# A change to a kernel

A Trainium2 kernel in raw Bass. Each change is traced through the code before it is run; then its result is given, and at the end why.

## The inputs

From the reference program:

~~~python
kernel_name = 'mk_gnn_preln_d4_gnn_r8_c96fd2'
~~~

The reference program's inputs, by name, type and shape:

~~~text
x: float32 [12500, 96]
src: int32 [200000]
dst: int32 [200000]
edge_attr_96: float32 [200000, 96]
L0_gnn_W0: float32 [2, 96, 96]
L0_gnn_b0: float32 [2, 96]
L0_gnn_W1: float32 [2, 96, 96]
L0_gnn_b1: float32 [2, 96]
L0_gnn_W2: float32 [2, 192, 96]
L0_gnn_b2: float32 [2, 96]
L1_gnn_W: float32 [96, 96]
L1_gnn_b: float32 [96]
L2_gnn_W1: float32 [96, 96]
L2_gnn_b1: float32 [96]
L2_gnn_W2: float32 [96, 96]
L2_gnn_b2: float32 [96]
L2_gnn_W3: float32 [96, 96]
L2_gnn_b3: float32 [96]
L3_gnn_Wm1: float32 [192, 96]
L3_gnn_bm1: float32 [96]
L3_gnn_Wm2: float32 [96, 96]
L3_gnn_bm2: float32 [96]
L3_gnn_Wu1: float32 [192, 96]
L3_gnn_bu1: float32 [96]
L3_gnn_Wu2: float32 [96, 96]
L3_gnn_bu2: float32 [96]
~~~

## The kernel

This version passes the check below. Parts that the changes do not touch are left out, as marked.

~~~python
from contextlib import ExitStack
import concourse.bass as bass
from concourse import mybir
F32 = mybir.dt.float32
I32 = mybir.dt.int32
I16 = mybir.dt.int16
F16 = mybir.dt.float16
BF16 = mybir.dt.bfloat16
FP8 = mybir.dt.float8e4
U8 = mybir.dt.uint8
ALU = mybir.AluOpType
ACT = mybir.ActivationFunctionType
AX = mybir.AxisListType.X
N, D = 12500, 96
E = 200000
NT = 98
NPAD = NT * 128
P = 128
TPG = 8
GE = P * TPG
GROUPS = -(-E // GE)
LAST = E - GE
MASKED = (GROUPS * GE - E) // TPG
TAIL = (GROUPS - 1) * GE
TAIL_TILES, TAIL_ROWS = -(-(E - TAIL) // P), (E - TAIL) % P
SHORT = 16 * (TPG - TAIL_TILES)
TAIL_WHOLE = TAIL + (E - TAIL) // P * P
WIN = 128
EXTRA = (N - 1) // WIN
SPLIT = 55
DB = 57
DG = 113
HEAD, SKIP = DB - SPLIT, DG - 108
GG = GROUPS - DG
DT = DG * TPG
TURNS, SLOTS, SIDE = 11, 8, 5
AC = 7
# ... lines 38 to 40 left out
FAR = -1.0e6
# ... lines 42 to 55 left out
CLEAR_AT = (0, 6400, 7957, 9514, 11071, N + WIN)
CONSTANTS = 8 + len(CLEAR_AT) - 1
PREPARE_AT = {32 * c - 22: c for c in range(1, BATCHES)}
SETUP_FD = 8
SETUP_ROWS = SETUP_FD + 7
SETUP_T = SETUP_ROWS + 2 + BATCHES + 2
# ... lines 62 to 75 stand in the diff
LISTS_AT = {1 + 3 * n: n for n in range(12)}
TURN_BATCH_AT = {32 * c - 21 + (FIRST_GROUP_QUAD - 32 * c + 24) % 5 + 5 * n: (c, n) for c in range(1, BATCHES) for n in range(2)}
LEAD = 5
PW, PQ = 3 * D + 2, 3 * D
TURN_AT = 3
HALVES, UNITS = 2, 2 * TURNS
UNIT_AT = 4
# ... lines 83 to 101 stand in the diff
       "clr": (0, 1, 1, 0, 0, 0, 1), "xc": (1, 1, 2, 1, 0, 0, 1), "sq": (1, 1, 2, 1, 0, 0, 1),
       "var": (1, 1, 2, 1, 0, 0, 1), "sd": (1, 1, 2, 1, 0, 0, 1), "read": (0, 1, 1, 1, 1, 1, 1),
       "chain": (3, 3, 7, 5, 1, 1, 6), "h": (1,) * 7, "hi": (1,) * 7, "r1": (1,) * 7, "mid": (1,) * 7, "lo": (1,) * 7, "tab": (1,) * 7, "par": (0, 1, 1, 1, 1, 1, 0),
       "tr": (0, 0, 0, 1, 1, 1, 1), "ev": (0, 0, 0, 1, 1, 1, 1), "pq": (0,) * 6 + (1,), "pqc": (0,) * 6 + (1,),
       "xl": (0, 0, 1, 1, 0, 0, 1), "res": (0, 0, 1, 1, 0, 0, 1), "ht": (0,) * 6 + (1,), "q": (0,) * 6 + (1,)}
def build(nc, t, out):
    ctx = ExitStack()
    with ctx:
        def sb(name, shape, dt=F32):
            return ctx.enter_context(nc.sbuf_tensor(name, shape, dt))
# ... lines 112 to 121 left out
        newparts = [nc.dram_tensor(f"newparts{k}", (P, NT * PQ), BF16, kind="Internal").ap() for k in range(2)]
        part_rows = [parts.rearrange("p (j q) -> (p j) q", q=PQ) for parts in newparts]
# ... lines 124 to 130 left out
        REL = sb("REL", [P, (GROUPS + 1) * TPG])
# ... lines 132 to 147 left out
        GP = [place.bitcast(BF16).rearrange("p (i q) -> p i q", i=TPG) for place in (
# ... lines 149 to 154 left out
        BLK = [work[:, k:k + (NT + 1) * WIN // 4].bitcast(FP8) for k in (2048, 8232)]
        OH = [work[:, k * TPG * WIN:(k + 1) * TPG * WIN].rearrange("p (i w) -> p i w", i=TPG) for k in range(2)]
        OHB = [work[:, k * TPG * WIN // 2:(k + 1) * TPG * WIN // 2].bitcast(BF16).rearrange("p (i w) -> p i w", i=TPG)
# ... lines 158 to 181 left out
        PCOL = sb("PCOL", [P, 1])
        START = sb("START", [P, GROUPS])
# ... lines 184 to 187 left out
        XI = sb("XI", [1, 3 * P], I32)
# ... lines 189 to 223 left out
        BASE_I, LAST_I = rowi[:, :], work[0:1, 7456:7456 + GROUPS].bitcast(I32)
        C_ROW, CX_ROW, BASE_F, NE_ROW = (rowf[:, k * GROUPS:(k + 1) * GROUPS] for k in range(4))
# ... lines 226 to 230 left out
        w_m1 = wt(8, D, 2)
        w_m2 = wt(10)
        w_u1 = [wt(11, D), wt(12, D)]
# ... lines 234 to 239 stand in the diff
        s_x = sem("s_x")
        s_w = sem("s_w")
        s_const = sem("s_const")
# ... lines 243 to 248 left out
        R = {name: sem(f"r_{name}") for name in PER if PER[name][1]}
# ... lines 250 to 255 left out
        p_ld = [sem(f"p_ld{m}") for m in range(AC)]
# ... lines 257 to 274 left out
        e_rows = [sem(f"e_rows{k}") for k in range(PLACE)]
        f_oh, f_sum, f_acc = (sem(n) for n in ("f_oh", "f_sum", "f_acc"))
        f_cp, f_turn = sem("f_cp"), sem("f_turn")
        g_cp, g_turn, s_parts = sem("g_cp"), sem("g_turn"), sem("s_parts")
        s_src = sem("s_src")
        f_rows = [sem(f"f_rows{k}") for k in range(PLACE)]
# ... lines 281 to 286 left out
        d_mm = sem("d_mm")
        d_cp = sem("d_cp")
        d_turn = sem("d_turn")
        d_add = sem("d_add")
# ... lines 291 to 295 left out
        TURN_B, PRE_B, OUT_B = (4, 3), ((5, 6), (2, 3)), (1, 7)
        EWIN = PS[0:D, OUT_B[0], 4 * D:4 * D + WIN]
        PLACES = PS[:, 7, 4 * D:4 * D + WIN]
# ... lines 299 to 307 left out
        def at(s, name, phase):
            return 0 if s is R else UNITS * sum(PER[name][:phase])
# ... lines 310 to 319 left out
        def tiles(half, u):
            if half == 0:
                return u * 5, 5, u * 2
# ... lines 323 to 333 stand in the diff
            return 4 if not isinstance(f, int) or f < FOURS else NT % 4
        def u3(ap, n):
            return ap[:, 0:n * D].rearrange("p (j f) -> p j f", f=D)
        def apart(phase, half, u):
            return phase > 0 and half == 1 and isinstance(u, int) and u == TURNS - 1
        def beside_last(half, u):
            return half == 1 and isinstance(u, int) and u == TURNS - 2
        def stat(s, name, phase, half, u, part):
            if isinstance(u, int) and u == TURNS - 1 and PER[name][phase] == 2:
# ... lines 343 to 365 left out
        def load(eng, etype, ap, hi):
            return nc.values_load(ap, engines=[etype], min_val=0, max_val=hi,
                                  skip_runtime_bounds_check_because=NONE)
        block = ctx.enter_context(nc.Block())
        ET = mybir.EngineType
        @block.sync
        def _(sp):
# ... lines 373 to 375 left out
            sp.dma_start(BASE_I[:, 0:GROUPS - 1], d2[:, :, 0], allow_slow_non_contiguous=True).then_inc(s_rows, 16)
            sp.dma_start(LAST_I[:, 0:GROUPS - 1], d2[:, :, GE - 1], allow_slow_non_contiguous=True).then_inc(s_rows, 16)
            first = (GROUPS - 1) * GE
# ... lines 379 to 412 left out
            for k, name in enumerate(("L2_gnn_b1", "L2_gnn_b2", "L2_gnn_b3")):
                sp.dma_start(b_l2[k], row(t[name]).to_broadcast([P, D])).then_inc(s_w, 16)
            for name, dst in (("dst", REL[:, :].bitcast(I32)), ("src", SRC[:, :])):
# ... lines 416 to 427 left out
                sp.dma_start(tail[:, TAIL_TILES:TPG],
                             t[name][0:P * (TPG - TAIL_TILES)].rearrange("(p i) -> p i", p=P)).then_inc(s_edges, 16)
            def load_pieces(d, b0, m, n):
                sp.wait_ge(d_mm, d * AC + (b0 * AC + m + n))
                sp.nop(nofuse=True)
                sp.dma_start(AB_BYTES[:, m * ACW:(m + n) * ACW], amat_rows[bass.ds(d * P, P), m * ACW:(m + n) * ACW]
                             ).then_inc(d_ld[m], 16)
            def load_block(d, b0):
                for m, n in LOADS:
                    load_pieces(d, b0, m, n)
            def load_parts(a, pieces):
                for m in pieces:
                    w = NT // AC * PQ
                    sp.dma_start(PARTS[:, m * w:(m + 1) * w], newparts[a % 2][:, m * w:(m + 1) * w]).then_inc(p_ld[m], 16)
            def new_parts(a):
                with sp.If(fast > 0):
                    for k in range(2):
# ... lines 445 to 456 stand in the diff
                    load_parts(a, (3, 6))
                with sp.Else():
# ... lines 459 to 462 left out
                    load_parts(a, range(AC))
            sp.wait_ge(s_ready, 1)
            n_extra = load(sp, ET.SP, NX[0:1, 0:1], EXTRA)
# ... lines 466 to 476 left out
            fast = load(sp, ET.SP, FAST[0:1, 0:1], 1)
            new_parts(1)
            with sp.If(fast > 0):
                sp.wait_ge(f_acc, 2 + GG)
                sp.wait_ge(d_add, 1 + DB)
# ... lines 482 to 488 left out
                         ).then_inc(s_deg, 16)
            for a in range(1, 6):
# ... lines 491 to 498 stand in the diff
            def attributes(row):
                return t["edge_attr_96"][bass.ds(row, GE), :].rearrange("(p i) f -> p (i f)", i=TPG)
            def table_window(g, k, reused=True):
                if reused:
                    sp.wait_ge(e_pre, g * 2 - 6)
                base = load(sp, ET.SP, BASE_I[0:1, bass.ds(g, 1)], N - 1)
                sp.dma_start(QW[:, k, :], qtable[bass.ds(base, WIN), :]).then_inc(e_q[k], 16)
            def edge_loads(g, row, k):
                sp.wait_ge(e_sum, g + 1)
                if isinstance(g, int) and g == GROUPS - 1:
                    whole, rest = t["edge_attr_96"][TAIL:TAIL_WHOLE, :], t["edge_attr_96"][TAIL_WHOLE:E, :]
                    sp.dma_start(ATTR[k % 2][:, 0:(TAIL_TILES - 1) * D].rearrange("p (i f) -> p i f", f=D),
                                 whole.rearrange("(i p) f -> p i f", p=P)).then_inc(e_attr[k % 2], 16)
                    sp.dma_start(ATTR[k % 2][0:TAIL_ROWS, (TAIL_TILES - 1) * D:TAIL_TILES * D], rest
# ... lines 513 to 526 left out
            def turned_rows(f):
                n = fours(f)
                sp.dma_start(HT[:, 0:n * P], hturned[:, bass.ds(f * (4 * P), n * P)]).then_inc(z_ht, 16)
                sp.dma_start(XF[:, 0:n * D], xres[:, bass.ds(f * (4 * D), n * D)]).then_inc(z_xl, 16)
# ... lines 531 to 569 left out
            with sp.Else():
                edge_network(False)
                with sp.If(n_extra > 0):
                    sp.wait_ge(e_acc, 2 + GROUPS)
                    with sp.Fori(0, EXTRA) as j:
                        sp.wait_ge(x_acc, j + (6 * EXTRA + 1))
                        base = load(sp, ET.SP, XI[0:1, bass.ds(j + P, 1)], N - 1)
                        row = load(sp, ET.SP, XI[0:1, bass.ds(j + 2 * P, 1)], LAST)
                        sp.dma_start(ATTR[0], attributes(row)).then_inc(x_ld, 16)
                        sp.dma_start(QW[:, 0, :], qtable[bass.ds(base, WIN), :]).then_inc(x_ld, 16)
# ... lines 580 to 586 left out
            sp.dma_start(out[N - N % P:N, :], HF[0:N % P, D:2 * D]).then_inc(z_st, 16)
            sp.wait_ge(z_st, 16 * (FOURS + 3))
        @block.gpsimd
        def _(pool):
            pool.memset(QW[:, :, :], 0.0).then_inc(s_const, 1)
            pool.memset(ones[:, :], 1.0).then_inc(s_const, 1)
            pool.iota(IOI[:, 0:MW], pattern=[[1, MW]], base=0, channel_multiplier=0).then_inc(s_const, 1)
            pool.iota(IOI[:, MW:MW + 1], pattern=[[1, 1]], base=0, channel_multiplier=1).then_inc(s_const, 1)
# ... lines 595 to 598 left out
            pool.affine_select(out=ident[:, :], in_=ident[:, :], compare_op=ALU.not_equal, fill=1.0,
                               base=0, pattern=[[-1, P]], channel_multiplier=1).then_inc(s_const, 1)
# ... lines 601 to 615 left out
            def gather(a, k, i, landed):
                pool.indirect_dma_start(G[:, k, i, 0:D], None, table_rows[a % 2],
                                        bass.IndirectOffsetOnAxis(ap=IDX[:, k, i:i + 1], axis=0)).then_inc(landed, 16)
            def group(a, k, when, idx, landed):
                pool.wait_ge(idx, when)
                pool.nop(nofuse=True)
                for i in range(TPG):
                    gather(a, k, i, landed)
            def extras(a):
                with pool.If(n_extra > 0):
                    with pool.Fori(0, EXTRA) as j:
                        group(a, 0, j + (a * EXTRA + 1), x_idx, x_rows[a // 4])
            def first_tile(g, i):
# ... lines 629 to 648 stand in the diff
                window_rows(1)
                pool.wait_ge(s_parts, 16 * UNITS)
                pool.wait_ge(s_src, 7)
                c = 2
                for g in range(GG):
# ... lines 654 to 656 left out
                    for i in range(tiles_of(g, GG)):
                        rows_of(0, g, i)
            def all_groups(a):
                with pool.Fori(0, GROUPS // 2) as i:
# ... lines 661 to 663 left out
            def aggregation(a):
# ... lines 665 to 667 left out
                with pool.If(fast > 0):
                    if a == 1:
                        for k in range(2):
# ... lines 671 to 678 stand in the diff
                    pool.nop(nofuse=True)
                    all_groups(a)
            def edge_network():
                pool.wait_ge(S["tab"], 16 * done(S, "tab", 6))
                pool.nop(nofuse=True)
                for g in range(GROUPS):
                    if g >= PLACE:
                        pool.wait_ge(e_pre, 2 * (g - PLACE + 1))
                    for n in range(tiles_of(g, GROUPS)):
                        gather_tile(6, g % PLACE, g * TPG + n, n, e_rows[g % PLACE])
# ... lines 689 to 692 left out
            with pool.If(fast == 0):
                pool.wait_ge(f_sum, 2 + GG)
# ... lines 695 to 703 left out
        def _(act):
            def load_in(v):
# ... lines 706 to 710 left out
                if whole_tiles < n:
                    act.dma_start(XIN[v % 4][0:N % P, whole_tiles * D:(whole_tiles + 1) * D],
                                 t["x"][N - N % P:N, :]).then_inc(n_xt, 16)
# ... lines 714 to 765 left out
            def store_rows(s, phase, half, u):
# ... lines 767 to 772 left out
                act.dma_start(tables[phase % 2][:, bass.ds(t0 * D, n * D)], h[:, 0:n * D]).then_inc(s["tab"], 16)
                if PHASES[phase] in ("l0b", "l1", "l2c"):
                    act.dma_start(xres[:, bass.ds(t0 * D, n * D)], xl[:, 0:n * D]).then_inc(s["res"], 16)
# ... lines 776 to 805 left out
            def evict(phase, half, u):
# ... lines 807 to 822 left out
                if PHASES[phase] == "l2c":
                    act.wait_ge(S["ev"], this(S, "ev", phase, v))
                    act.dma_start(hturned[:, bass.ds(t0 * P, n * P)], hts[0:D, 0:n * P]).then_inc(S["ht"], 16)
            def load_x(phase, half, u, first=False):
# ... lines 827 to 833 left out
                if PHASES[phase] != "l0b":
                    act.dma_start(xl[:, 0:n * D], xres[:, bass.ds(t0 * D, n * D)]).then_inc(loaded, 16)
# ... lines 836 to 839 left out
                if cut:
                    act.dma_start(xl[0:N % P, 2 * D:3 * D], src[N - N % P:N, :]).then_inc(n_xt, 16)
# ... lines 842 to 941 left out
            def place_quad(q):
# ... lines 943 to 947 left out
                if q % QUADS == 0 and b >= 2:
                    act.wait_ge(d_mm, AC * b)
                    act.wait_ge(a_st[b % 2], 16 * (b // 2))
                    act.wait_ge(b_chk, 2 * b - 3)
                blocks = BLK[(b + 1) % 2].rearrange("p (j k) -> p j k", k=WIN)
# ... lines 953 to 958 left out
            def first_pass():
                at_r = {0: (0, stage_clear), 1: (0, copy_turned_parts), 4: (0, square), 6: (0, root),
                        8: (0, rows_and_first), 10: (0, second_part), 12: (0, store_parts)}
                for q in range(DB * QUADS):
# ... lines 963 to 966 left out
                    for half, r0 in enumerate((6, 22)):
                        if r == r0 and half == 0:
                            act.wait_ge(d_add, 1 + HEAD + SIDE * i)
                        if r == r0 and half == 1:
                            act.wait_ge(f_acc, 2 + SLOTS * i + UNIT_AT - SKIP)
                        if r - r0 in at_r:
                            at_r[r - r0][1](S, 1, half, i - 1)
                act.wait_ge(d_add, 1 + DB)
                act.wait_ge(f_acc, 2 + GG)
# ... lines 976 to 983 left out
            def nodes(s, phase):
                with act.Fori(0, TURNS - 1) as u:
                    for half in range(HALVES):
                        unit(s, phase, half, u)
                last_x(phase)
                last_units(s, phase)
# ... lines 990 to 1004 stand in the diff
                act.activation(DINV[:, :], DEG[:, :], ACT.Sqrt).then_inc(s_rt, 1)
            def index(g, k, when, used, done, first=0):
                act.wait_ge(used, when)
                act.nop(nofuse=True)
                act.activation(IDX[:, k, :], SRC[:, bass.ds(g * TPG + first * TPG, TPG)], ACT.Copy).then_inc(done, 1)
            def indices(a):
                with act.Fori(0, GROUPS // 2) as i:
                    for k in range(2):
                        index(i * 2 + k, k, i * 2 + (a * GROUPS + k + 1), a_sum, a_idx)
            def copy_turned(when, turned, done):
                act.wait_ge(turned, when)
# ... lines 1016 to 1046 left out
            def extras(a):
                with act.If(n_extra > 0):
# ... lines 1049 to 1052 left out
                    with act.Fori(0, EXTRA) as j:
# ... lines 1054 to 1056 left out
                        act.activation(IDX[:, 0, :], SRC[:, bass.ds(g * TPG, TPG)], ACT.Copy).then_inc(x_idx, 1)
# ... lines 1058 to 1070 left out
            with act.If(fast == 0):
                act.wait_ge(f_sum, 2 + GG)
# ... lines 1073 to 1080 left out
            for a in range(1, 6):
                if a == 1:
                    for k in range(2):
                        act.wait_ge(a_st[k], 16 * ((DB + 1 - k) // 2))
# ... lines 1085 to 1108 left out
        def _(dve):
# ... lines 1110 to 1119 left out
            def link(ins):
                steps[0] += 1
                ins.then_inc(s_dv, 1)
                dve.wait_ge(s_dv, steps[0])
            stt = dve.scalar_tensor_tensor
            top, none, ok, mdeg = (okrow[:, k:k + 1] for k in range(4))
# ... lines 1126 to 1198 left out
            def weights():
                dve.wait_ge(s_pe, 4)
                link(dve.tensor_copy(WTR[0:D, :, 0:D + 1], PS[0:D, 3, 0:4 * P].rearrange("f (c k) -> f c k", c=4)[:, :, 0:D + 1]))
                assert steps[0] == SETUP_TURNED
# ... lines 1203 to 1209 left out
                link(dve.memset(MRING[:, :, MW:MW + 1], 1.0))
            def guards():
                link(dve.tensor_scalar(top, BASE_F[:, DG:DG + 1], float(DB * WIN), None, ALU.is_lt))
# ... lines 1213 to 1220 stand in the diff
                link(dve.tensor_reduce(on_time, NE_ROW[:, 0:ends_n], AX, ALU.min))
                link(dve.tensor_scalar(on_time, on_time, float(4 * WIN), None, ALU.is_ge))
                link(dve.tensor_tensor(ok, ok, on_time, ALU.mult))
                g1 = DG + SLOTS + UNIT_AT - SKIP
                link(stt(out=NE_ROW[:, 0:TURNS - 1], in0=IOF[0:1, 0:TURNS - 1], scalar=-float(4 * WIN),
                         in1=BASE_F[:, g1:g1 + (TURNS - 2) * SLOTS + 1:SLOTS], op0=ALU.mult, op1=ALU.add))
                link(dve.tensor_reduce(on_time, NE_ROW[:, 0:TURNS - 1], AX, ALU.min))
                link(dve.tensor_scalar(on_time, on_time, float((SPLIT + 4) * WIN), None, ALU.is_ge))
                link(dve.tensor_tensor(ok, ok, on_time, ALU.mult))
# ... lines 1230 to 1233 left out
            def edge_lists():
                dve.wait_ge(s_edges, 16 * 12)
                link(dve.tensor_copy(REL[:, :], REL[:, :].bitcast(I32)))
                link(dve.tensor_scalar(REL[:, :], REL[:, :], PCOL[:, 0:1], None, ALU.add))
            def edge_places():
                every = REL[:, 0:GROUPS * TPG].rearrange("p (g i) -> p g i", i=TPG)
                link(dve.tensor_tensor(every, every, START[:, :].unsqueeze(2).to_broadcast([P, GROUPS, TPG]), ALU.subtract))
            def edge_masks():
                general, tail = (REL[:, n * TPG:(n + 1) * TPG] for n in (GROUPS, GROUPS - 1))
                link(dve.tensor_scalar(general, general, START[:, GROUPS - 1:GROUPS], None, ALU.subtract))
# ... lines 1244 to 1249 stand in the diff
                if phase and isinstance(v, int) and v == UNITS - 1:
                    own, first = (r_last, 0) if s is R else (n_last, sum(PER["chain"][1:phase]))
                    ins.then_inc(own, 1)
                    dve.wait_ge(own, first + n[0])
                    return
                first = 0 if s is R else at(s, "chain", phase) - sum(PER["chain"][1:phase])
                ins.then_inc(s["chain"], 1)
                dve.wait_ge(s["chain"], v * PER["chain"][phase] + (first + n[0]))
            def centred(s, phase, half, u, n, src):
# ... lines 1259 to 1261 left out
                then(s, phase, v, n, dve.tensor_scalar(mean, mean, -1.0 / D, None, ALU.mult))
# ... lines 1263 to 1310 left out
            def finish(s, phase, half, u, n, part=0):
# ... lines 1312 to 1319 left out
                if name == "l0a":
                    h_free(s, phase, half, u)
                    dve.tensor_tensor(rows, prod, per_node(inv, size), ALU.mult).then_inc(s["h"], 1)
# ... lines 1323 to 1325 left out
                if name == "l0b" and part == 0:
                    dve.tensor_tensor(xc, prod, per_node(inv, size), ALU.mult).then_inc(s["read"], 1)
# ... lines 1328 to 1336 left out
                dve.scalar_tensor_tensor(out=rows, in0=xc, scalar=0.0,
                                         in1=per_node(dinv if name in ("l2a", "l2b") else inv, size),
                                         op0=ALU.max, op1=ALU.mult).then_inc(s["h"], 1)
# ... lines 1340 to 1346 left out
            def rest(s, phase, half, u):
# ... lines 1348 to 1350 left out
                dve.tensor_tensor(u3(bufs[1] if phase else RIN, size), u3(bufs[6 if PHASES[phase] == "l2c" else 2], size),
                                  parts_of(phase, half, u)[0], ALU.subtract).then_inc(s["r1"], 1)
            def third_part(s, phase, half, u):
# ... lines 1354 to 1357 left out
                dve.tensor_tensor(parts[2], u3(left, size), parts[1], ALU.subtract).then_inc(s["lo"], 1)
# ... lines 1359 to 1509 left out
            def one_hot(dst, rel, places=PLACES):
                return dve.tensor_tensor(dst, places.unsqueeze(1).to_broadcast([P, TPG, WIN]),
                                         rel.unsqueeze(2).to_broadcast([P, TPG, WIN]), ALU.is_equal)
# ... lines 1513 to 1515 left out
            def messages(k, v, outs, done, first=0):
                for b in range(2):
                    dve.wait_ge(outs, v + (b + 1 + first))
                    dve.tensor_tensor(MSG[:, 4 * b:4 * b + 4, :],
                                      PS[:, OUT_B[b], 0:4 * D].rearrange("p (i f) -> p i f", f=D),
                                      ATTR[k][:, 4 * b * D:4 * (b + 1) * D].rearrange("p (i f) -> p i f", f=D),
                                      ALU.mult).then_inc(done, 1)
# ... lines 1523 to 1527 left out
            def make(g, k, when, used, done, first=0, places=PLACES, tiles_of=OH):
                dve.wait_ge(used, when)
                one_hot(tiles_of[k], REL[:, bass.ds(g * TPG + first * TPG, TPG)], places).then_inc(done, 1)
            def add(g, k, v, sums, accs, rows, net=False, first=0, dense=None, accumulated=None):
                base = load(dve, ET.DVE, BASE_I[0:1, bass.ds(g + first, 1)], N - 1)
                dve.wait_ge(sums, v + 3)
                dve.wait_ge(accs, v + 2 if accumulated is None else accumulated)
                if dense is not None:
                    dve.wait_ge(d_add, dense)
                accumulate(rows, base, EWIN if net else PS[0:rows, k, 0:WIN]).then_inc(accs, 1)
            def extras(a, rows, net=False):
                with dve.If(n_extra > 0):
                    with dve.Fori(0, EXTRA) as j:
                        v = j + (a * EXTRA + 1)
                        g = load(dve, ET.DVE, XI[0:1, bass.ds(j, 1)], GROUPS)
                        base = load(dve, ET.DVE, XI[0:1, bass.ds(j + P, 1)], N - 1)
                        dve.wait_ge(x_acc, v)
                        dve.tensor_scalar(XREL[:, :], REL[:, bass.ds(g * TPG, TPG)], SHIFT[:, bass.ds(j, 1)], None,
                                          ALU.subtract).then_inc(x_sub, 1)
                        dve.wait_ge(x_sub, v)
                        one_hot(OH[0], XREL[:, :]).then_inc(x_oh, 1)
                        if net:
                            dve.wait_ge(x_ld, j * 32 + 32)
                            messages(0, j * 2, x_out, x_msg)
                        dve.wait_ge(x_sum, v)
# ... lines 1553 to 1559 stand in the diff
                    dve.tensor_reduce(tile[:, 0:D], PS[:, bank, 0:3 * D].rearrange("p (m f) -> p f m", m=3), AX,
                                      ALU.add).then_inc(d_cp, 1)
                def add_block(d, windows):
                    block_cols = AGG[0:D, block_nodes(d):block_nodes(d) + WIN]
                    dve.wait_ge(d_turn, d + (b0 + 1))
                    dve.wait_ge(f_acc, windows + (g0 + 2))
                    dve.wait_ge(d_add, d + (b0 + 1))
# ... lines 1567 to 1610 stand in the diff
                chains = {}
                def sum_parts(d):
                    tile = DSB[d % 3]
                    dve.wait_ge(d_mm, (d + 2) * AC)
                    dve.tensor_reduce(tile[:, 0:D], PS[:, 2 + d % 2, 0:3 * D].rearrange("p (m f) -> p f m", m=3), AX,
                                      ALU.add)
                    dve.tensor_copy(tile[:, D:D + 1], PS[:, 2 + d % 2, 3 * D:3 * D + 1]).then_inc(d_cp, 1)
                def add_block(d):
                    block_cols = AGG[0:rows, block_nodes(d):block_nodes(d) + WIN]
                    dve.wait_ge(d_turn, d + 1)
                    dve.wait_ge(f_acc, added["groups"] + 2)
                    dve.wait_ge(d_add, d + 1)
                    dve.tensor_tensor(block_cols, block_cols, PS[0:rows, 2 + d % 2, 3 * P:4 * P], ALU.add
                                      ).then_inc(d_add, 1)
                    added["blocks"] += 1
                def sum_group(g):
                    dve.wait_ge(f_sum, g + 3)
# ... lines 1628 to 1694 left out
            def can_be_fast():
                dve.wait_ge(b_chk, 2 * DB)
# ... lines 1697 to 1716 left out
            def all_groups(a, rows):
                g0 = a * GROUPS
# ... lines 1719 to 1737 left out
            def edge_network(units):
# ... lines 1739 to 1756 left out
                dve.tensor_copy(ESTART, START[:, :]).then_inc(e_places, 1)
# ... lines 1758 to 1784 left out
                dve.tensor_tensor(MSG[:, 0:TAIL_TILES, :],
                                  PS[:, OUT_B[0], 0:TAIL_TILES * D].rearrange("p (i f) -> p i f", f=D),
                                  ATTR[1][:, 0:TAIL_TILES * D].rearrange("p (i f) -> p i f", f=D),
                                  ALU.mult).then_inc(e_msg, 1)
# ... lines 1789 to 1800 left out
            with dve.If(fast == 0):
                dve.wait_ge(f_sum, 2 + GG)
# ... lines 1803 to 1826 left out
        def _(pe):
# ... lines 1828 to 1841 left out
            pe.matmul(PS[:, 1, 0:GROUPS], ones[0:1, :], BASE_F, start=True, stop=True).then_inc(s_pe, 1)
# ... lines 1843 to 1848 left out
            pe.wait_ge(s_dv, SETUP_TURNED)
# ... lines 1850 to 1939 left out
            def window_sums(k, rows, done, place=None):
                place = k if place is None else place
# ... lines 1942 to 1950 left out
            def first_layer(k, q, done, tiles_in=TPG):
                for b in range(-(-tiles_in // 4)):
                    bank, n = PRE_B[k][b], min(tiles_in - 4 * b, 4)
# ... lines 1954 to 1960 left out
            def edge_out(v, rel, done, tiles_in=TPG):
                for b in range(-(-tiles_in // 4)):
                    pe.wait_ge(rel, v + (b + 1))
# ... lines 1964 to 1973 left out
            def group(k, v, landed, rows_sem, oh, sums, accs, rows):
                pe.wait_ge(oh, v + 1)
                pe.wait_ge(rows_sem, landed)
                pe.wait_ge(accs, v + 1)
                window_sums(k, rows, sums)
            def all_groups(a, rows):
                with pe.Fori(0, GROUPS // 2) as i:
# ... lines 1981 to 1983 left out
                with pe.If(n_extra > 0):
                    pe.wait_ge(a_acc, 2 + (a + 1) * GROUPS)
                    with pe.Fori(0, EXTRA) as j:
                        pe.wait_ge(x_oh, j + (a * EXTRA + 1))
# ... lines 1988 to 2016 stand in the diff
                        j = m * piece_tiles + jj
                        last = pe.matmul(PS[:, dense_bank(d), 0:PQ], AB[m][:, jj * WIN:(jj + 1) * WIN].bitcast(FP8),
                                         PARTS[:, j * PQ:j * PQ + PQ], start=(j == 0), stop=(j == NT - 1))
                    last.then_inc(d_mm, 1)
                def turn_sums(d):
                    pe.wait_ge(d_cp, d + (b0 + 1))
# ... lines 2023 to 2063 stand in the diff
                    if w % 4 == 0:
                        pe.wait_ge(b_oh, w // 4 + 1)
                    if w >= 3:
# ... lines 2067 to 2070 left out
                def turn_batch(c, n, groups=0):
# ... lines 2072 to 2074 left out
                    pe.wait_ge(f_acc, groups + 2)
                    turned["batches"] += 1
                    values = LOWS if n == 0 else RB[:, P:2 * P]
# ... lines 2078 to 2084 stand in the diff
                    for i in range(n):
                        last = pe.matmul(PS[:, 0, 0:PQ + 1], OHB[g % 2][:, i, :], GP0[:, g % 2, i, 0:PQ + 1],
                                         start=(i == 0), stop=(i == n - 1))
                    last.then_inc(f_sum, 1)
# ... lines 2089 to 2091 left out
                def turn_sums(d):
                    pe.wait_ge(d_cp, d + 1)
                    pe.transpose(PS[0:D + 1, 2 + d % 2, 3 * P:4 * P], DSB[d % 3], ident[:, :]).then_inc(d_turn, 1)
                def beside(q):
                    d, k = divmod(q, QUADS)
# ... lines 2097 to 2117 left out
                for d in range(DB):
                    pe.wait_ge(b_ev, WPB * (d + 1))
                    if d >= 2:
                        pe.wait_ge(d_add, d)
                    w = 0
                    for j in range(NT):
# ... lines 2124 to 2131 left out
                        if j % (NT // AC) == NT // AC - 1:
                            last.then_inc(d_mm, 1)
# ... lines 2134 to 2137 left out
                pe.wait_ge(d_add, 1 + DB)
                pe.wait_ge(s_ones, 1)
                last_units(S, 1)
            def edge_network(units):
                def hidden_layer(g, k, quad):
                    pe.wait_ge(e_oht, g + 1)
                    pe.wait_ge(e_q[k % 4], quad * 16 + (k // 4 + 1) * 16)
                    short = SHORT if isinstance(g, int) and g == GROUPS - 1 else 0
                    pe.wait_ge(e_rows[k % 4], quad * (16 * TPG) + ((k // 4 + 1) * 16 * TPG - short))
                    first_layer(k % 2, k % 4, e_pre, tiles_of(g))
                def tiles_of(g):
                    return TAIL_TILES if isinstance(g, int) and g == GROUPS - 1 else TPG
# ... lines 2150 to 2249 left out
~~~

## The check

Each version is built for the chip and then run in the instruction-level simulator with its race detector on. The run must end, and the outputs must be finite and agree with the reference within bounds. A version can fail by a data race, a semaphore race, a deadlock, NaN or inf, wrong values, a read of memory that it has not written, or a refusal by the build. The simulator fills memory that was never written with NaN and refuses most reads of bytes that still belong to an earlier tile.

## Change 1, to the kernel above

~~~diff
--- before.py
+++ after.py
@@ -62,14 +62,25 @@
 SETUP_EXTRA = SETUP_T + 3 + 18 + 4
 SETUP_ROWI = SETUP_EXTRA + 2 + 6
 SETUP_TURNED = SETUP_ROWI + 1
-SETUP_DONE = SETUP_TURNED + 6 + 3 + 3 + 2 + 4 + 4 + 2 + 7
+SETUP_DONE = SETUP_TURNED + 6 + 3 + 3 + 2 + 4 + 4 + 2 + 7 + 2 * 8
 COUNTED = SETUP_DONE + 4
 DEGREES = COUNTED + 5 + 3
-PIECES_FIRST, PIECES_TENTHS = 10, 48
-def pieces_before(t):
-    if t <= SKIP:
+DENSE = (57, 55, 57, 57, 57, 54)
+FROM = [0 if n == DB else HEAD for n in DENSE]
+FIRST_OF = [2 * n - 1 for n in DENSE]
+GATHERED = [GROUPS - g for g in FIRST_OF]
+BEGIN = [g - 108 for g in FIRST_OF]
+DENSE_0 = [sum(DENSE[:a]) for a in range(7)]
+GATHERED_0 = [sum(GATHERED[:a]) for a in range(7)]
+SPLITS = sorted(set(DENSE) - {DB})
+MASKS = 2
+PIECES_FIRST, PIECES_HUNDREDTHS = 10, {57: 480, 55: 442, 54: 424}
+def pieces_before(a, t):
+    if t <= BEGIN[a]:
         return 0
-    return min(DB * AC, PIECES_FIRST + (t - 1 - SKIP) * PIECES_TENTHS // 10)
+    return min(DENSE[a] * AC, PIECES_FIRST + (t - 1 - BEGIN[a]) * PIECES_HUNDREDTHS[DENSE[a]] // 100)
+def slots_of(a):
+    return range(min(0, BEGIN[a]), TURNS * SLOTS)
 PLACE = 4
 FIRST_QUAD = HEAD * QUADS
 FIRST_GROUP_QUAD = FIRST_QUAD + 5 * SKIP
@@ -83,19 +94,19 @@
 LATE = 3
 FOURS = NT // 4
 UT = 5
-def unit_slots():
+def unit_slots(a):
     slots, free = {}, 0
     for u in range(TURNS - 1):
-        done = (HEAD + SIDE * (u + 1)) * AC + TURN_AT + 1
-        first = max(free, next(t for t in range(TURNS * SLOTS) if pieces_before(t + 1) >= done))
+        done = (HEAD - FROM[a] + SIDE * (u + 1)) * AC + TURN_AT + 1
+        first = max(free, next(t for t in range(TURNS * SLOTS) if pieces_before(a, t + 1) >= done))
         second = max(first + 4, (u + 1) * SLOTS + UNIT_AT)
         slots[0, u], slots[1, u] = first, second
         free = second + 3
     return slots
-UNIT_SLOTS = unit_slots()
-def units_in(t):
-    return [(half, u, t - UNIT_SLOTS[half, u]) for u in range(TURNS - 1) for half in range(HALVES)
-            if 0 <= t - UNIT_SLOTS[half, u] < 4]
+UNIT_SLOTS = [unit_slots(a) for a in range(6)]
+def units_in(a, t):
+    return [(half, u, t - UNIT_SLOTS[a][half, u]) for u in range(TURNS - 1) for half in range(HALVES)
+            if 0 <= t - UNIT_SLOTS[a][half, u] < 4]
 PHASES = ("in", "l0a", "l0b", "l1", "l2a", "l2b", "l2c")
 PRODUCT_AFTER = {"l0b": 1, "l1": 1, "l2a": 1, "l2b": 1, "l2c": 0}
 PER = {"uns": (0, 1, 1, 0, 0, 0, 0), "ags": (0, 1, 1, 1, 1, 1, 1), "hts": (0, 1, 1, 0, 0, 0, 0), "out": (0, 1, 1, 1, 1, 1, 1),
@@ -234,6 +245,8 @@
         w_u2 = wt(13)
         b_l2 = [wt(14 + k, P) for k in range(3)]
         bcols = sb("bcols", [D, 2])
+        MASKED_REL = sb("MASKED_REL", [P, len(SPLITS), MASKS * TPG])
+        BELOW = sb("BELOW", [P, MASKS, TPG])
         PS = ctx.enter_context(nc.psum_tensor("PS", [P, 8, 512], F32))
         s_edges = sem("s_edges")
         s_rows = sem("s_rows")
@@ -323,11 +336,12 @@
             return u * 4 + SPLIT, 3 if isinstance(u, int) and u == TURNS - 1 else 4, u * 2 + 1
         def block_nodes(d):
             return (d + SPLIT if d < HEAD else d - HEAD) * WIN
-        def place_of(g):
-            return (g + SKIP) % PLACE
-        def landed(g, passes=0):
-            every = -(-(GG - g % PLACE) // PLACE)
-            return (passes * every + g // PLACE + 1) * 16 * TPG
+        def place_of(a, g):
+            return (g + BEGIN[a]) % PLACE
+        def landed(a, g):
+            place = place_of(a, g)
+            earlier = sum(place_of(b, n) == place for b in range(a) for n in range(GATHERED[b]))
+            return (earlier + g // PLACE + 1) * 16 * TPG
         def rows_dram(ap, t0, n):
             return ap[bass.ds(t0 * P, n * P), :].rearrange("(j p) f -> p j f", p=P)
         def fours(f):
@@ -445,12 +459,12 @@
                         sp.wait_ge(a_st[k], 16 * ((DB + 1 - k) // 2))
                     sp.wait_ge(S["par"], prev16(S, "par", a, UNITS - 3))
                     for m in range(AC):
-                        sp.wait_ge(d_mm, a * DB * AC + m + 1)
+                        sp.wait_ge(d_mm, DENSE_0[a] * AC + m + 1)
                         if m not in (3, 6):
                             load_parts(a, (m,))
                         for first, n in LOADS:
                             if m == first + n - 1:
-                                load_pieces(0, a * DB, first, n)
+                                load_pieces(FROM[a], DENSE_0[a] - FROM[a], first, n)
                     if a < 3:
                         sp.wait_ge(S["uns"], done(S, "uns", a))
                     sp.wait_ge(S["par"], 16 * done(S, "par", a))
@@ -491,8 +505,8 @@
                 if a > 1:
                     new_parts(a)
                 with sp.If(fast > 0):
-                    with sp.Fori(1, DB) as d:
-                        load_block(d, a * DB)
+                    with sp.Fori(FROM[a] + 1, FROM[a] + DENSE[a]) as d:
+                        load_block(d, DENSE_0[a] - FROM[a])
             sp.wait_ge(s_const, 1)
             sp.dma_start(qtable[NPAD:NPAD + WIN, :], QW[:, 1, :]).then_inc(s_x, 16)
             sp.wait_ge(s_x, 16)
@@ -629,20 +643,20 @@
                 tile = (DG + g) * TPG + i
                 pool.indirect_dma_start(GP0[:, g % 2, i, 0:PQ], None, part_rows[0],
                                         bass.IndirectOffsetOnAxis(ap=SRC[:, tile:tile + 1], axis=0)
-                                        ).then_inc(f_rows[place_of(g)], 16)
+                                        ).then_inc(f_rows[place_of(0, g)], 16)
             def gather_tile(a, k, tile, i, landed):
                 pool.indirect_dma_start(G[:, k, i, 0:D], None, table_rows[a % 2],
                                         bass.IndirectOffsetOnAxis(ap=SRC[:, tile:tile + 1], axis=0)).then_inc(landed, 16)
             def rows_of(a, g, i):
                 if i == 0 and (a or g > 1):
-                    pool.wait_ge(f_sum, a * GG + g - 1 if a else g + 1)
+                    pool.wait_ge(f_sum, GATHERED_0[a] + g - 1 if a else g + 1)
                 if a == 0:
                     first_tile(g, i)
                 else:
-                    tile = (DG + g) * TPG + i
-                    pool.indirect_dma_start(GP[place_of(g)][:, i, :], None, part_rows[a % 2],
+                    tile = (FIRST_OF[a] + g) * TPG + i
+                    pool.indirect_dma_start(GP[place_of(a, g)][:, i, :], None, part_rows[a % 2],
                                             bass.IndirectOffsetOnAxis(ap=SRC[:, tile:tile + 1], axis=0)
-                                            ).then_inc(f_rows[place_of(g)], 16)
+                                            ).then_inc(f_rows[place_of(a, g)], 16)
             def tiles_of(g, groups):
                 return TPG if g < groups - 1 else TAIL_TILES
             def first_aggregation():
@@ -671,8 +685,8 @@
                             pool.wait_ge(a_st[k], 16 * ((DB + 1 - k) // 2))
                     pool.wait_ge(S["par"], 16 * done(S, "par", a))
                     pool.nop(nofuse=True)
-                    for g in range(GG):
-                        for i in range(tiles_of(g, GG)):
+                    for g in range(GATHERED[a]):
+                        for i in range(tiles_of(g, GATHERED[a])):
                             rows_of(a, g, i)
                 with pool.Else():
                     pool.wait_ge(S["tab"], 16 * done(S, "tab", a))
@@ -990,15 +1004,15 @@
             def beside(a):
                 if a == 1:
                     degrees()
-                for t in range(TURNS * SLOTS):
-                    for half, u, q in units_in(t):
+                for t in slots_of(a):
+                    for half, u, q in units_in(a, t):
                         if q == 0 and half == 0:
-                            act.wait_ge(d_add, a * DB + HEAD + SIDE * (u + 1) + 1)
+                            act.wait_ge(d_add, DENSE_0[a] + HEAD - FROM[a] + SIDE * (u + 1) + 1)
                         if q == 0 and half == 1:
-                            act.wait_ge(f_acc, a * GG + SLOTS * (u + 1) + UNIT_AT - SKIP + 2)
+                            act.wait_ge(f_acc, GATHERED_0[a] + SLOTS * (u + 1) + UNIT_AT - BEGIN[a] + 2)
                         step(S, a + 1, q, half, u)
-                act.wait_ge(d_add, 1 + (a + 1) * DB)
-                act.wait_ge(f_acc, 2 + (a + 1) * GG)
+                act.wait_ge(d_add, 1 + DENSE_0[a + 1])
+                act.wait_ge(f_acc, 2 + GATHERED_0[a + 1])
                 last_units(S, a + 1, True)
             def degrees():
                 act.wait_ge(s_dv, DEGREES)
@@ -1213,8 +1227,16 @@
                 link(dve.tensor_scalar(none, C_ROW[:, GROUPS - 1:GROUPS], 0.0, None, ALU.is_equal))
                 link(dve.tensor_tensor(ok, top, none, ALU.mult))
                 clear_of, on_time = okrow[:, 6:7], okrow[:, 7:8]
-                link(dve.tensor_scalar(clear_of, BASE_F[:, DG:DG + 1], float((SPLIT - UT) * WIN), None, ALU.is_ge))
+                g1 = min(FIRST_OF)
+                link(dve.tensor_scalar(clear_of, BASE_F[:, g1:g1 + 1], float((SPLIT - UT) * WIN), None, ALU.is_ge))
                 link(dve.tensor_tensor(ok, ok, clear_of, ALU.mult))
+                for split in SPLITS:
+                    g1 = 2 * split - 1
+                    link(dve.tensor_scalar(top, BASE_F[:, g1:g1 + 1], float(split * WIN), None, ALU.is_lt))
+                    link(dve.tensor_tensor(ok, ok, top, ALU.mult))
+                    g1 += MASKS
+                    link(dve.tensor_scalar(top, BASE_F[:, g1:g1 + 1], float(split * WIN), None, ALU.is_ge))
+                    link(dve.tensor_tensor(ok, ok, top, ALU.mult))
                 ends_n, g1 = FOURS - 1, SLOTS + LATE
                 link(stt(out=NE_ROW[:, 0:ends_n], in0=IOF[0:1, 0:ends_n], scalar=-float(4 * WIN),
                          in1=BASE_F[:, g1:g1 + (ends_n - 1) * SLOTS + 1:SLOTS], op0=ALU.mult, op1=ALU.add))
@@ -1244,6 +1266,15 @@
                 link(dve.memset(general[0:MASKED, :], FAR))
                 link(dve.memset(tail[:, TAIL_TILES:TPG], FAR))
                 link(dve.memset(tail[TAIL_ROWS:P, TAIL_TILES - 1:TAIL_TILES], FAR))
+                for n, split in enumerate(SPLITS):
+                    g1 = 2 * split - 1
+                    rel = REL[:, g1 * TPG:(g1 + MASKS) * TPG].rearrange("p (g i) -> p g i", i=TPG)
+                    link(dve.tensor_tensor(BELOW[:, :, :], rel, START[:, g1:g1 + MASKS].unsqueeze(2).to_broadcast(
+                        [P, MASKS, TPG]), ALU.add))
+                    link(dve.tensor_scalar(BELOW[:, :, :], BELOW[:, :, :], PCOL[:, 0:1], None, ALU.subtract))
+                    link(dve.tensor_scalar(BELOW[:, :, :], BELOW[:, :, :], float(split * WIN), FAR, ALU.is_lt, ALU.mult))
+                    link(dve.tensor_tensor(MASKED_REL[:, n, :].rearrange("p (g i) -> p g i", i=TPG), rel, BELOW[:, :, :],
+                                           ALU.add))
                 assert steps[0] == SETUP_DONE
             def then(s, phase, v, n, ins):
                 n[0] += 1
@@ -1553,7 +1584,14 @@
                         accumulate(rows, base, EWIN if net else PS[0:rows, 0, 0:WIN]).then_inc(x_acc, 1)
                     dve.wait_ge(x_acc, (a + 1) * EXTRA + 1)
             def beside(a):
-                g0, b0 = a * GG, a * DB
+                g0, b0 = GATHERED_0[a], DENSE_0[a] - FROM[a]
+                def make_own(g, bank, when):
+                    if DENSE[a] == DB or g >= MASKS:
+                        make(g, bank, when, f_sum, f_oh, first=FIRST_OF[a], tiles_of=OHB)
+                        return
+                    dve.wait_ge(f_sum, when)
+                    one_hot(OHB[bank], MASKED_REL[:, SPLITS.index(DENSE[a]), g * TPG:(g + 1) * TPG], PLACES
+                            ).then_inc(f_oh, 1)
                 def sum_parts(d):
                     bank, tile = dense_bank(d), dense_tile(d)
                     dve.wait_ge(d_mm, d * AC + (b0 + 2) * AC)
@@ -1567,44 +1605,44 @@
                     dve.tensor_tensor(block_cols, block_cols, PS[0:D, dense_bank(d), 3 * P:4 * P], ALU.add
                                       ).then_inc(d_add, 1)
                 def window(t):
-                    g = t - SKIP
+                    g = t - BEGIN[a]
                     dve.wait_ge(f_sum, g + (g0 + 3))
                     dve.tensor_reduce(WSB[t % 2], PS[:, t % 2, 0:3 * D].rearrange("p (m f) -> p f m", m=3), AX,
                                       ALU.add).then_inc(f_cp, 1)
-                    if g + 2 < GG:
-                        make(g + 2, t % 2, g + (g0 + 3), f_sum, f_oh, first=DG, tiles_of=OHB)
+                    if g + 2 < GATHERED[a]:
+                        make_own(g + 2, t % 2, g + (g0 + 3))
                 def add_window(g, k, blocks):
-                    base = load(dve, ET.DVE, BASE_I[0:1, bass.ds(g + DG, 1)], N - 1)
+                    base = load(dve, ET.DVE, BASE_I[0:1, bass.ds(g + FIRST_OF[a], 1)], N - 1)
                     dve.wait_ge(f_turn, g + (g0 - GG + 1))
                     dve.wait_ge(f_acc, g + (g0 + 2))
-                    dve.wait_ge(d_add, blocks + (b0 + 1))
+                    dve.wait_ge(d_add, blocks + (DENSE_0[a] + 1))
                     accumulate(D, base, PS[0:D, k, 3 * P:4 * P]).then_inc(f_acc, 1)
                 def slot(t):
-                    pieces = range(pieces_before(t), pieces_before(t + 1))
-                    blocks = max(0, (pieces_before(t) - TURN_AT - 1) // AC)
-                    if t > SKIP:
-                        add_window(t - 1 - SKIP, (t - 1) % 2, blocks)
-                    for half, u, q in units_in(t):
+                    pieces = range(pieces_before(a, t), pieces_before(a, t + 1))
+                    blocks = max(0, (pieces_before(a, t) - TURN_AT - 1) // AC)
+                    if t > BEGIN[a]:
+                        add_window(t - 1 - BEGIN[a], (t - 1) % 2, blocks)
+                    for half, u, q in units_in(a, t):
                         step(S, a + 1, q, False, half, u)
                     for piece in pieces:
-                        d, m = divmod(piece, AC)
-                        if m == TURN_AT and d:
-                            add_block(d - 1, max(0, t - SKIP))
+                        n, m = divmod(piece, AC)
+                        if m == TURN_AT and n:
+                            add_block(FROM[a] + n - 1, max(0, t - BEGIN[a]))
                         if m == AC - 1:
-                            sum_parts(d)
-                    if t >= SKIP:
+                            sum_parts(FROM[a] + n)
+                    if t >= BEGIN[a]:
                         window(t)
-                    for half, u, q in units_in(t):
+                    for half, u, q in units_in(a, t):
                         step(S, a + 1, q, True, half, u)
                 for k in range(2):
-                    make(k, (k + SKIP) % 2, g0 + 2, f_sum, f_oh, first=DG, tiles_of=OHB)
+                    make_own(k, (k + BEGIN[a]) % 2, g0 + 2)
                 ready(a)
-                for t in range(TURNS * SLOTS):
+                for t in slots_of(a):
                     if a == 1 and t == SLOTS:
                         degrees()
                     slot(t)
-                add_block(DB - 1, GG - 1)
-                add_window(GG - 1, (SLOTS - 1) % 2, DB)
+                add_block(FROM[a] + DENSE[a] - 1, GATHERED[a] - 1)
+                add_window(GATHERED[a] - 1, (SLOTS - 1) % 2, DENSE[a])
                 last_units(S, a + 1)
             def first_pass():
                 rows, added = D + 1, {"blocks": 0, "groups": 0}
@@ -1988,29 +2026,29 @@
                         pe.wait_ge(x_rows[a // 4], j * (16 * TPG) + (a % 4 * EXTRA + 1) * 16 * TPG)
                         window_sums(0, rows, x_sum)
             def with_dense(a):
-                g0, b0 = a * GG, a * DB
+                g0, b0 = GATHERED_0[a], DENSE_0[a] - FROM[a]
                 piece_tiles = NT // AC
                 def gathered(t):
-                    g = t - SKIP
+                    g = t - BEGIN[a]
                     pe.wait_ge(f_oh, g0 + g + 1)
-                    short = 0 if t % PLACE != PLACE - 1 else SHORT * (a + (g == GG - 1))
-                    pe.wait_ge(f_rows[t % PLACE], landed(g, a) - short)
+                    short = 0 if t % PLACE != PLACE - 1 else SHORT * (a + (g == GATHERED[a] - 1))
+                    pe.wait_ge(f_rows[t % PLACE], landed(a, g) - short)
                     pe.wait_ge(f_acc, g0 + g + 1)
-                    tiles_in = TAIL_TILES if g == GG - 1 else TPG
+                    tiles_in = TAIL_TILES if g == GATHERED[a] - 1 else TPG
                     for n in range(tiles_in):
                         last = pe.matmul(PS[:, t % 2, 0:PQ], OHB[t % 2][:, n, :], GP[t % PLACE][:, n, :],
                                          start=(n == 0), stop=(n == tiles_in - 1))
                     last.then_inc(f_sum, 1)
                 def turn_window(t):
-                    pe.wait_ge(f_cp, g0 - GG + t - SKIP + 1)
+                    pe.wait_ge(f_cp, g0 - GG + t - BEGIN[a] + 1)
                     pe.transpose(PS[0:D, t % 2, 3 * P:4 * P], WSB[t % 2], ident[:, :]).then_inc(f_turn, 1)
                 def piece(d, m):
                     if m in LOADED:
                         pe.wait_ge(d_ld[m], d * 16 + (b0 - DB + 1) * 16)
                     if m == 0:
                         pe.wait_ge(d_add, d + b0)
-                    if d == 0:
-                        pe.wait_ge(d_add, b0 + 1)
+                    if d == FROM[a]:
+                        pe.wait_ge(d_add, DENSE_0[a] + 1)
                         pe.wait_ge(p_ld[m], 16 * a)
                     pe.nop(nofuse=True)
                     for jj in range(piece_tiles):
@@ -2023,41 +2061,41 @@
                     pe.transpose(PS[0:D, dense_bank(d), 3 * P:4 * P], dense_tile(d)[:, 0:D], ident[:, :]
                                  ).then_inc(d_turn, 1)
                 def slot(t):
-                    for half, u, q in units_in(t):
+                    for half, u, q in units_in(a, t):
                         if q == 0:
                             step(S, a + 1, 0, False, half, u)
-                    first, end = pieces_before(t), pieces_before(t + 1)
+                    first, end = pieces_before(a, t), pieces_before(a, t + 1)
                     for p in range(first, end):
-                        d, m = divmod(p, AC)
-                        if m == TURN_AT and d:
-                            turn_sums(d - 1)
+                        n, m = divmod(p, AC)
+                        if m == TURN_AT and n:
+                            turn_sums(FROM[a] + n - 1)
                         if p == AC:
                             pe.wait_ge(S["read"], done(S, "read", a))
                             name = "hts" if a < 3 else "ev"
                             pe.wait_ge(S[name], done(S, name, a))
-                        piece(d, m)
-                        if p == first and t > SKIP:
+                        piece(FROM[a] + n, m)
+                        if p == first and t > BEGIN[a]:
                             turn_window(t - 1)
                         if p == min(first + PRODUCT_AFTER[PHASES[a + 1]], end - 1):
                             products(t)
                     if first == end:
-                        if t > SKIP:
+                        if t > BEGIN[a]:
                             turn_window(t - 1)
                         products(t)
-                    if t >= SKIP:
+                    if t >= BEGIN[a]:
                         gathered(t)
-                    for half, u, q in units_in(t):
+                    for half, u, q in units_in(a, t):
                         if q > 0:
                             step(S, a + 1, q, True, half, u)
                 def products(t):
-                    for half, u, q in units_in(t):
+                    for half, u, q in units_in(a, t):
                         if q == 1:
                             step(S, a + 1, 0, True, half, u)
-                for t in range(TURNS * SLOTS):
+                for t in slots_of(a):
                     slot(t)
-                turn_sums(DB - 1)
+                turn_sums(FROM[a] + DENSE[a] - 1)
                 turn_window(TURNS * SLOTS - 1)
-                pe.wait_ge(d_add, 1 + b0 + DB)
+                pe.wait_ge(d_add, 1 + DENSE_0[a + 1])
                 last_units(S, a + 1)
             def first_pass():
                 def build_window(w):
@@ -2078,7 +2116,7 @@
                     pe.transpose(TURNED_B, values.bitcast(F32), ident[:, :]).then_inc(b_tr, 1)
                 def gathered(g):
                     pe.wait_ge(f_oh, g + 1)
-                    pe.wait_ge(f_rows[place_of(g)], landed(g) - (SHORT if g == GG - 1 else 0))
+                    pe.wait_ge(f_rows[place_of(0, g)], landed(0, g) - (SHORT if g == GG - 1 else 0))
                     pe.wait_ge(f_acc, g + 2)
                     pe.wait_ge(b_bt, turned["batches"])
                     n = TPG if g < GG - 1 else TAIL_TILES
~~~

### Trace

1. Hunks in diff order.
   - Constants: SETUP_DONE +16; new per-pass tables DENSE, FROM, FIRST_OF, GATHERED, BEGIN, DENSE_0, GATHERED_0, SPLITS; `pieces_before(a, t)`; `slots_of(a)`.
   - `unit_slots(a)`, UNIT_SLOTS as a list, `units_in(a, t)`.
   - SBUF MASKED_REL and BELOW.
   - `place_of(a, g)`, `landed(a, g)` (f_rows).
   - SP: d_mm waits, d_ld loads, Fori bounds.
   - Pool: f_sum waits, SRC tile index, GP place, f_rows.
   - ACT `beside`: d_add and f_acc waits.
   - DVE guards (okrow) and masks (MASKED_REL, BELOW).
   - DVE `beside`: OHB, f_oh, f_cp, f_turn, f_acc, d_add.
   - PE `with_dense`: the same semaphores, PS banks 0, 1 and the dense banks, and the slot loop; `first_pass` argument change.

2. Tables. FROM = 0,2,0,0,0,2. FIRST_OF = 113,109,113,113,113,107. GATHERED = 83,87,83,83,83,89. BEGIN = 5,1,5,5,5,-1. SPLITS = [54, 55]. DENSE_0 = 0,57,112,169,226,283,337. GATHERED_0 = 0,83,170,253,336,419,508. Each pass gathers at t = BEGIN..87, which matches 88 - BEGIN.

3. Setup count: is +16 right? Guards add four links for each of two splits, 8. Masks add four for each, 8. The sum matches `+ 2 * 8`, so the assert closes.

4. Masks: do they select the right edges? `edge_lists` adds PCOL and `edge_places` subtracts START, so REL is dst + p - start. BELOW adds START and subtracts PCOL, giving dst, then becomes FAR or zero. MASKED_REL is rel plus that, far from any place. For split 54, groups 107 and 108 are masked, and the guards demand base(107) < 6912 <= base(109). Edges below node 6912 then lie in groups below 109, inside the dense matrix made from groups below 113. Split 55 works alike with 109 and 111. Every instruction goes through `link`, so BELOW is ordered for reuse. The two tiles take 192 bytes per partition.

5. Dense counters. For pass 5, `b0` = 283 - 2 = 281 and d runs 2..55. PE waits d_add >= d + b0 = 283 + n, which with the initial one means block n-2 is added, enough for alternating banks. d_ld wants (n + 283 - 57 + 1) * 16, one load per block since pass 1. The first load uses d = FROM, and the Fori covers 3..55. For pass 1 it covers 3..56. `block_nodes(2)` is 0, so pass 1 covers node blocks 0..54 and pass 5 covers 0..53. The counters agree.

6. Gathered counters. Pass 5 starts at t = -1; Python gives -1 % 2 = 1 and -1 % 4 = 3. `place_of(5, 0)` = 3, the same as PE's `t % PLACE`. Pool waits f_sum >= 419 + g - 1, i.e. group g-4 has been consumed. For g = 0 an older reader of that place could remain; Pool's wait on `S["par"]` for the previous phase comes first, and those parts follow `act.wait_ge(f_acc, 2 + GATHERED_0[a + 1])`. The tail group always has t = 87, place 3, so `SHORT * (a + last)` is right. `landed` sums earlier uses of the place. f_oh, f_cp and f_turn use g0 and g0 - 83 consistently. `make_own` fills bank 1 first in every pass, as BEGIN is odd. These close.

7. Piece totals. Pass 5 at t = 88: 10 + 88 * 424 // 100 = 383, clipped to 378 = 54 * 7. Pass 1: 10 + 86 * 442 // 100 = 390, clipped to 385. 57-block passes: 10 + 82 * 480 // 100 = 403, clipped to 399. All pieces run before t = 88.

8. Do all unit steps also fit below t = 88? A unit takes slots with `0 <= t - UNIT_SLOTS[a][half, u] < 4`, so its first slot must be at most 84.
   - 57-block pass, u = 9: done = (2 + 50) * 7 + 4 = 368. At t = 80, 10 + 75 * 480 // 100 = 370; at t = 79 it is 365. First = 80, second = max(84, 84) = 84. Steps at 84..87 fit exactly.
   - Pass 1, u = 9: done = 50 * 7 + 4 = 354. At t = 79, 10 + 78 * 442 // 100 = 354. u = 8 has first 71, second 76, free 79. So first = 79, second = max(83, 84) = 84. Fits.
   - Pass 5, u = 9: done = 354. `pieces_before(5, t + 1)` = 10 + (t + 1) * 424 // 100. At t = 80: 81 * 424 = 34344, giving 343 + 10 = 353, one short. At t = 81: 347 + 10 = 357. For u = 8, done = 319 gives t = 72, second = 76, free = 79. So first = 81 and second = max(85, 84) = 85.
   Unit (1, 9) of pass 5 therefore wants t = 85, 86, 87, 88.

9. Does anything run t = 88? `slots_of(5)` is `range(-1, 88)`, and ACT, DVE and PE all loop over it. Step q = 3 of unit (half 1, u = 9), phase 6, is emitted on none of the three. `last_units` handles the last units; its body and that of `step` are left out, as is the use of `beside_last`, so which instructions q = 3 holds is not printed. What is printed: `free = second + 3` lets the next unit overlap only the fourth step; that step likely has its own work, and a unit likely ends with its stores.

10. Consequence. `store_rows` puts `S["tab"]` for each unit and PER gives "tab" one for phase 6. Pool's edge network starts with `pool.wait_ge(S["tab"], 16 * done(S, "tab", 6))`, a count that includes all units. If q = 3 carries the store, tab stays 16 short and Pool waits for ever; the table rows of tiles 91..94 (9 * 4 + 55) are also missing. Were q = 3 to hold earlier DVE or ACT work, the per-unit counts h, ev, ht or chain would fall short, with later waits such as `v * PER["chain"][phase]` unmet. Every such count is absolute, so a missing increment cannot be made up.

11. Remaining places. `add_block` and `add_window` order each other with `blocks + DENSE_0 + 1` and `windows + g0 + 2`; at t = 0 in pass 5, `add_window(0, 1, 0)` follows `window(-1)`, and PE's `turn_window(-1)` reads WSB[1]. The ending uses bank 1 for t = 87. The clear-of guard uses group 107, whose base near node 6848 exceeds 6400. No further fault appears.

12. Weighing. The counters and masks hold, but pass 5's slow piece rate misses the threshold by a single piece at t = 80 and pushes the last side unit to 85..88, past the end of the loop. The dropped fourth step leaves semaphore counts short on every schedule. The forecast is a hang, most likely in or before the edge network's wait on the table; wrong values would follow only if the dropped step signalled nothing. The uncertainty is the unseen content of `step` at q = 3.

Verdict before the run: it deadlocks (chance of passing: 17 in 100).

### Result

The version deadlocked.

~~~text
DeadlockException: Deadlock detected!
simulate(): machine quiescent with 7 timeline(s) still parked — deadlock:
  Core 0: PE waits for DVE, DVE waits for PE.
  The program has branches, so an instruction said to be still to come may never run.
  Core 0: PE is stuck at I-102030 (EventSemaphore, just before kernel.py:1927): n_pqc (Sem131) is 20 and must be >= 21. DVE I-48903 (TensorCopy, kernel.py:1396) would add 1, but comes 24 instructions after I-48858, where DVE is stuck; 5 more instructions would add to it.
  Core 0: DVE is stuck at I-48858 (TensorTensor, kernel.py:1330): n_out (Sem113) is 131 and must be >= 132. PE I-102035 (Matmult, kernel.py:1927) would add 1, but comes 5 instructions after I-102030, where PE is stuck; 5 more instructions would add to it.
  Core 0: ACT is stuck at I-29225 (EventSemaphore, just before kernel.py:849): n_res (Sem133) is 1024 and must be >= 1040. ACT I-29264 (DMACopy, kernel.py:789) would add 16, but comes 22 instructions after this wait, on the same engine; 5 more instructions would add to it.
  Core 0: PL is stuck at I-15204 (EventSemaphore, just before kernel.py:648): n_tab (Sem126) is 2432 and must be >= 2480. ACT I-29263 (DMACopy, kernel.py:787) would add 16, but comes 21 instructions after I-29225, where ACT is stuck; 5 more instructions would add to it.
  Core 0: SP is stuck at I-625 (EventSemaphore, just before kernel.py:381): n_tab (Sem126) is 2432 and must be >= 2480. ACT I-29263 (DMACopy, kernel.py:787) would add 16, but comes 21 instructions after I-29225, where ACT is stuck; 5 more instructions would add to it.
~~~

## Trying a fix

Steps 8 to 10 found it: unit (1, 9) of pass 5 loses its fourth step. Hence `n_pqc` at 20 of 21 and `n_res` at 1024 of 1040, under PE's and ACT's waits. A repair must supply the one missing piece; only rate 54 falls short.

~~~diff
--- before.py
+++ after.py
@@ -75,5 +75,5 @@
 SPLITS = sorted(set(DENSE) - {DB})
 MASKS = 2
-PIECES_FIRST, PIECES_HUNDREDTHS = 10, {57: 480, 55: 442, 54: 424}
+PIECES_FIRST, PIECES_HUNDREDTHS = 10, {57: 480, 55: 442, 54: 425}
 def pieces_before(a, t):
     if t <= BEGIN[a]:
~~~

With 425, `pieces_before(5, 81)` is 10 + 344 = 354, so unit (0, 9) starts at 80 and (1, 9) at 84, ending at 87. Besides these, only unit (0, 5) moves, from 48 to 47, onto the fourth step of (1, 4), an overlap other units already have. The total still clips to 378, and the other rates stay. The edge network after the hang is unproven and could hide a second fault, but its counters do not depend on this rate. Chance of passing: 87 in 100.

The patched version passed the check.

It was not run on a chip. The run bears out that the one missing piece left the counts short, and settles the forecast's doubt about a second fault behind the hang, as far as this check goes. The patch cures the fault: pass 5 emits every step of unit (1, 9) again. It keeps 54 dense blocks, the masks and the other rates, and adds no wait. The try's "must supply the one missing piece" is too strict: emitting the fourth step after the loop would be another way, not tried here. That this step holds the increments of `n_pqc` and `n_res` stands in left-out lines; the counts and the passing patch fit it.

## Why change 1 failed

The rule is the code's own slot arithmetic: a unit's four steps are emitted only if its first slot is at most 84, since the loops end at 87, and no printed line asserts it. Before the change one rate and one length served passes 1 to 5, and they met that limit exactly, with the last pair of units at 80 and 84. A chip would hang too (not run): the Trainium skill's page "Debugging Trainium Hangs" lists unsatisfiable semaphore waits as a cause.

The trace in hindsight. The forecast of a hang was right. Step 8 decided it, and step 9 showed that no engine emits the last step; their numbers recount correctly. Step 10 is false in "tab stays 16 short": n_tab is 2432 against 2480, 48 short, in part because ACT is parked on n_res before further stores. The stall begins before the table wait, in PE against DVE and in ACT, whose next n_res adder is its own store after that wait. The result settles the doubt whether q = 3 signals anything: later counts run short. Steps 9 and 10 rested on the left-out bodies of `step` and `last_units`, and step 9 said so. The closures of steps 3 to 6 agree with the patched version, which keeps those lines; of the piece totals in step 7 only pass 5's rate differs there, and its total still clips to 378.

To carry over. When the rates or lengths of a static software schedule change, compute for each pass the slot of the last unit's final step and compare it with the end of the loop that emits it; a step past the end vanishes silently and leaves short the semaphore counts that it would have raised.
